# Layer norm, convolution attention and a top-two mixture of GELU experts

A Trainium2 kernel in raw Bass, and a series of changes to it. Each change is traced through the code, then its result is given.

Each engine runs its own program inside one block, and semaphores alone order the engines against each other and against the DMAs. In a loop over 32 token tiles, VectorE normalises rows, PE transposes and projects them, ScalarE and VectorE split the values into bfloat16 high and low halves, and the z logits of each batch but the last go through a softmax. VectorE then picks two experts per token, and a list loop of eight steps turns the choices into gather indices, with ScalarE scaling one-hots, PE accumulating them and `listmm_done` releasing the double-buffered one-hot slots. Convolution units are started early in that loop: `convolve` on PE raises `conv_done` and `evacuate` on ScalarE raises `aoevac_done`. Expert tiles then gather rows, apply the two weight layers with GELU between them, and carry the remaining convolution units.

## The inputs

The reference program's inputs, by name, type and shape:

~~~text
L0_attn_x: float32 [4, 1024, 256]
L0_attn_W_A: float32 [16, 256]
L0_attn_W_V: float32 [256, 256]
L0_attn_W_O: float32 [256, 256]
L0_attn_b_O: float32 [256]
L0_ffn_router_w: float32 [8, 256]
L0_ffn_w1: float32 [8, 1024, 256]
L0_ffn_w2: float32 [8, 256, 1024]
~~~

## The kernel

This version passes the check below. Parts that the changes do not touch are left out, as marked.

~~~python
from contextlib import ExitStack
import concourse.bass as bass
from concourse import mybir
F32 = mybir.dt.float32
BF16 = mybir.dt.bfloat16
I32 = mybir.dt.int32
U32 = mybir.dt.uint32
ALU = mybir.AluOpType
ACT = mybir.ActivationFunctionType
AX = mybir.AxisListType
P = 128
B, S, D = 4, 1024, 256
NH, HD = 16, 16
NE, H = 8, 1024
TOK = B * S
NT = TOK // P
NJ = S // P
KD = D // P
KH = H // P
NP = NE + NH + D
TS = 256
NTILE = (2 * TOK) // TS + NE - 1
NCOL = NTILE * TS // P
ROW = D + NE
PADROWS = 2 * P
NZ = S + P
HG = NH // NJ
NU = B * NJ
LEAD = 3
SH = 6
MAYBE = NU + NJ - SH
LN = ((0, 4), (4, 8), (8, 16), (16, 24), (24, 32))
NPS = 4
LATE0 = 24
PIECE = 1024
NPIECE = NE * 2 * KD * H // PIECE
NSTG = 4
ON_POOL = NPIECE - 2
NB_E = 8
SCALE = float(HD) ** -0.5
EPS = 1e-5
C_ID, C_P, C_EW, C_S, C_PAD = 0, 128, 129, 137, 137 + NTILE
C_F = C_PAD + NCOL
C_UT, C_ONE, C_IR, C_IA = 0, 128, 256, 384
C_B = C_IA + NCOL
def build(nc, x, routerT, waT, wvT, woT, b_o, w1T, w2T, const_f, const_b, zeros, out):
# ... lines 47 to 52 left out
    with ExitStack() as ctx:
        xn_dram = nc.dram_tensor("xn_table", [TOK + PADROWS, ROW], F32).ap()
        z_dram = nc.dram_tensor("z_reversed", [B, NJ, HG, 2, NZ], BF16).ap()
        v_dram = nc.dram_tensor("v_halves", [B, P, 2 * NH * NJ * HD], BF16).ap()
# ... lines 57 to 59 left out
        def sb(name, shape, dt, zone=None):
            size = 4 if dt in (F32, I32, U32) else 2
            for n in shape[1:]:
                size *= n
            c = cursor if zone is None else zone
            t = nc.alloc_sbuf_tensor_at(name, shape, dt, offset=c[0])
            c[0] += (size + 31) // 32 * 32
            return t
# ... lines 68 to 142 left out
        bank = [ctx.enter_context(nc.psum_tensor(f"bank{i}", [P, 512], F32)) for i in range(4)]
        psz = ctx.enter_context(nc.psum_tensor("bank45", [P, 2, 512], F32))
        bank6 = ctx.enter_context(nc.psum_tensor("bank6", [P, 512], F32))
        bank7 = ctx.enter_context(nc.psum_tensor("bank7", [P, 512], F32))
# ... lines 147 to 156 left out
        def sems(text):
            return [ctx.enter_context(nc.semaphore(n)) for n in text.split()]
# ... lines 159 to 178 left out
        V_SLOT = (0, 1, 2, 1)
        def w_piece(c):
            m, e, f = c // (NPIECE // 2), c % (NPIECE // 2) // 2, c % 2
            s = stage[:, c % NSTG, :]
            if m == 0:
                return w1s[:, e, 0, f], w1s[:, e, 1, f], s, w1_v[e, f]
            half = w2s[:, e, f * KH // 2:(f + 1) * KH // 2]
            return half[:, :, 0:D], half[:, :, D:2 * D], s.rearrange("p (c d) -> p c d", d=D), w2_v[e, f]
        def piece_at(t):
            return 3 * (t // 4) + t % 4 if t % 4 < 3 else None
        def acc_before(n, b, j):
            if isinstance(n, int):
                return 2 * n + min(max(n - NJ + SH, 0), NU) // 2
            return 20 * b + 2 * j + (j - NJ + SH) // 2
        def for_tiles(eng, run):
            def units(n, b, j):
                conv = (b, j + SH) if j + SH < NJ else (b + 1, j + SH - NJ)
                proj = (conv[0] - 1, conv[1])
                if isinstance(n, int):
                    conv, proj = conv if n + SH < NU else None, proj if 0 <= n + SH - NJ < NU else None
                run(n, b, j, conv, proj)
            for n in range(NJ):
# ... lines 201 to 204 left out
            for n in range(NU - NJ, MAYBE):
                units(n, n // NJ, n % NJ)
            used = eng.value_load(tei[0:1, NTILE:NTILE + 1], min_val=2 * TOK // TS, max_val=NTILE)
            for n in range(MAYBE, NTILE):
                with eng.If(used > n):
                    units(n, n // NJ, n % NJ)
        block = ctx.enter_context(nc.Block())
        @block.sync
        def _(sp):
            sp.dma_start(xw[:, 0:NJ // 2, :], x_b[0, :, 0:NJ // 2]).then_inc(x_in[0], 16)
            sp.dma_start(cf[:, :], const_f).then_inc(const_in, 16)
            sp.dma_start(xw[:, NJ // 2:NJ, :], x_b[0, :, NJ // 2:NJ]).then_inc(x_in[4], 16)
            sp.dma_start(wcat[:, :, 0:NE], routerT.rearrange("(k p) n -> p k n", p=P)).then_inc(w_in, 16)
            sp.dma_start(wcat[:, :, NE:NE + NH], waT.rearrange("(k p) n -> p k n", p=P)).then_inc(w_in, 16)
            sp.dma_start(wcat[:, :, NE + NH:NP], wvT.rearrange("(k p) n -> p k n", p=P)).then_inc(w_in, 16)
            sp.dma_start(xw[:, NJ:2 * NJ, :], x_b[1]).then_inc(x_in[1], 16)
            sp.dma_start(cb[:, :], const_b).then_inc(const_in, 16)
            sp.dma_start(xw[:, 2 * NJ:3 * NJ, :], x_b[2]).then_inc(x_in[2], 16)
            sp.dma_start(xw[:, 3 * NJ:4 * NJ, :], x_b[3]).then_inc(x_in[3], 16)
            sp.dma_start(xn_dram[TOK:TOK + PADROWS, :], zeros).then_inc(pads_out, 16)
            sp.dma_start(out[TOK:TOK + PADROWS, :], zeros[:, 0:D]).then_inc(x_out, 16)
            def rows_out(b):
                sp.wait_ge(xn_done, NJ * (b + 1))
                sp.dma_start(xn_rows[b, :, :, 0:D], xw[:, NJ * b:NJ * (b + 1), :]).then_inc(xn_out, 16)
            def z_write(b):
                sp.wait_ge(zsplit_done, b + 1)
                sp.dma_start(z_dram[b].rearrange("u h l s -> (u h) l s"), zhl[:, :, :]).then_inc(z_out, 16)
            def v_write(b):
                sp.wait_ge(post_done, NJ * (b + 1))
                sp.dma_start(v_dram[b], vb[V_SLOT[b]][:, :, :, :, :].rearrange("p l h j d -> p (l h j d)")
                             ).then_inc(v_out[b - 1], 16)
            rows_out(0)
            for b in range(B):
                if b + 1 < B:
                    rows_out(b + 1)
                if b >= 1:
                    z_write(b - 1)
                    if b == 1:
                        v_write(b)
            sp.wait_ge(whi_done, NPIECE - 2)
            v_write(2)
            v_write(3)
            sp.wait_ge(gates_done, 1)
            sp.dma_start(xn_w8[:, :, D:ROW], t8[:, :, :]).then_inc(w8_out, 16)
            def toeplitz(u, b, j):
                src = z_dram[b, j]
                src = bass.AP(src.tensor, src.offset, [[1, P], [NZ, HG * 2], [1, S]])
                sp.dma_start(tz[:, j % 2].rearrange("p h l s -> p (h l) s"), src).then_inc(T_in[j % 2], 16)
            def reload(b, j, last):
                sp.wait_ge(conv_done, NJ * b + j + 1)
                if j + 2 < NJ:
                    toeplitz(NJ * b + j + 2, b, j + 2)
                elif not last:
                    toeplitz(NJ * b + j + 2, b + 1, j + 2 - NJ)
                if j == NJ - 1 and not last:
                    sp.dma_start(vb[0][:, :, :, :, :].rearrange("p l h j d -> p (l h j d)"),
                                 v_dram[b + 1]).then_inc(v_in, 16)
            sp.wait_ge(wlo_done, ON_POOL)
            sp.wait_ge(wlast_done, NPIECE - ON_POOL)
            sp.wait_ge(z_out, 16 * (B - 1))
            toeplitz(0, 0, 0)
# ... lines 266 to 269 left out
            for b in range(B - 1):
                sp.wait_ge(v_out[b], 16)
            sp.wait_ge(list_done, 1)
            sp.wait_ge(z_out, 16 * B)
# ... lines 274 to 285 left out
        def _(pool):
            nc.gpsimd.memset(held[:, :], 0.0).then_inc(held_done, 1)
            nc.gpsimd.memset(zhl[:, :, S:NZ], 0.0).then_inc(zpad_done, 1)
            for c in range(ON_POOL):
                hi, lo, s, _src = w_piece(c)
                pool.wait_ge(whi_done, c + 1)
                nc.gpsimd.tensor_tensor(lo, s, hi, ALU.subtract).then_inc(wlo_done, 1)
            def hold(i, n):
                if not isinstance(n, int):
                    nc.gpsimd.tensor_tensor(held[:, i:i + 1], held[:, 4:5], held[:, 4:5], ALU.add)
            def gather(n, s, si):
                nc.gpsimd.tensor_copy(idxs[:, si, :], idt[:, bass.ds(2 * n, 2)]).then_inc(idx_done, 1)
                pool.wait_ge(idx_done, n + 1)
                hold(0, n)
                for m in range(2):
                    nc.gpsimd.indirect_dma_start(
                        out=xs[:, s, m, :], out_offset=None, in_=xn_dram[:, :],
                        in_offset=bass.IndirectOffsetOnAxis(ap=idxs[:, si, m:m + 1], axis=0),
                    ).then_inc(g_in[s], 16)
# ... lines 305 to 325 left out
            def add_rows(b, j, before):
                pool.wait_ge(at_done, NJ * b + j + 1)
                pool.wait_ge(acc_out, 16 * before)
                hold(3, b)
                k = (j - 1) % 4
                nc.gpsimd.dma_start(out_pair[(NJ // 2) * b + j // 2], at[:, k:k + 2, :],
                                    accum_op=ALU.add).then_inc(acc_out, 16)
            pool.wait_ge(const_in, 32)
            for u in range(2 * NT // NB_E):
# ... lines 335 to 350 left out
        def _(a):
            def load_piece(c):
                if c >= NSTG:
                    a.wait_ge(wlo_done, c - NSTG + 1)
                _hi, _lo, s, src = w_piece(c)
                a.dma_start(s, src).then_inc(
                    stage_in[c % NSTG], 16)
            def split_hi(c):
                hi, _lo, s, _src = w_piece(c)
                a.wait_ge(stage_in[c % NSTG], 16 * (c // NSTG + 1))
                nc.scalar.activation(hi, s, ACT.Copy).then_inc(whi_done, 1)
            def std_of(g):
                lo, hi = LN[g]
                a.wait_ge(aggr_done, hi)
                nc.scalar.activation(std[:, lo:hi], mv[:, lo:hi, 1], ACT.Sqrt,
                                     bias=eps[:, :]).then_inc(std_done, 1)
            def turned_in(t):
                a.wait_ge(tp_done, t + 1)
                if t >= 2:
                    a.wait_ge(proj_done, t - 1)
                nc.scalar.activation(xnT[:, t % 2].rearrange("p k n -> p (k n)"), ps_t[t % 2][:, 0:D],
                                     ACT.Copy).then_inc(xnT_done, 1)
            def z_exp(b):
                a.wait_ge(zneg_done, b + 1)
                if b >= 1:
                    a.wait_ge(zsplit_done, b)
                nc.scalar.activation(ez[:, ::-1], psz[0:NH, :, :].rearrange("p a n -> p (a n)"), ACT.Exp,
                                     bias=zst[:, 1:2], scale=SCALE,
                                     accum_out=zst[:, 2:3]).then_inc(zexp_done, 1)
            def z_hi(b):
                a.wait_ge(zrec_done, b + 1)
                if b >= 1:
                    a.wait_ge(z_out, 16 * b)
                nc.scalar.activation(zhl[:, 0, 0:S], ez[:, :], ACT.Copy,
                                     scale=zst[:, 3:4]).then_inc(zhi_done, 1)
            def evacuate(n, b, j):
                a.wait_ge(conv_done, n + 1)
                if j == 0 and not (isinstance(b, int) and b == 0):
                    a.wait_ge(aocur_done, b)
                dst = ao_acc[:, :, HG * HD * j:HG * HD * (j + 1)].rearrange("p i (h d) -> p h i d", h=HG)
                nc.scalar.activation(dst, ps_c.rearrange("p (h i d) -> p h i d", h=HG, d=HD),
                                     ACT.Copy).then_inc(aoevac_done, 1)
            a.wait_ge(eps_done, 1)
            a.wait_ge(x_in[4], 16)
            for c in range(NSTG - 1):
                load_piece(c)
            std_of(0)
            turned_in(0)
            std_of(1)
            for t in range(NT):
                b, j = t // NJ, t % NJ
                if t + 1 < NT:
                    turned_in(t + 1)
                c = piece_at(t)
                if c is not None:
                    split_hi(c)
                    if c >= 1:
                        load_piece(c + 2)
                a.wait_ge(proj_done, t + 1)
                if j == 0 and b == 3:
                    a.wait_ge(v_out[0], 16)
                nc.scalar.activation(vb[V_SLOT[b]][:, 0, :, j, :],
                                     ps_p[t % NPS][:, NE + NH:NP].rearrange("p (h d) -> p h d", h=NH),
                                     ACT.Copy).then_inc(vhi_done, 1)
                if j == 2 and b >= 1:
                    z_exp(b - 1)
                if j == 5 and b >= 1:
                    z_hi(b - 1)
                if j == 0 and b + 2 < len(LN):
                    std_of(b + 2)
            a.wait_ge(xn_out, 16 * B)
            for c in range(LATE0, NPIECE):
                split_hi(c)
                if c + 2 < NPIECE:
                    load_piece(c + 2)
                if c == LATE0:
                    a.wait_ge(rsub_done, 1)
                    nc.scalar.activation(prob[:, :, :], prob[:, :, :], ACT.Exp).then_inc(route_exp, 1)
            for u in range(2 * NT // NB_E):
                a.wait_ge(oneh_done, u + 1)
                if u >= 2:
                    a.wait_ge(listmm_done, u - 1)
                k = NB_E * (u % 2)
                for i in range(0, NB_E, 2):
                    t = (NB_E * u + i) // 2
                    ins = nc.scalar.activation(oha[:, k + i:k + i + 2, 0, :], ohe[:, k + i:k + i + 2, :],
                                               ACT.Copy, scale=float(t + 1))
                ins.then_inc(tile_part, 1)
                if u == 0:
                    for b in range(B - 1):
                        a.wait_ge(v_out[b], 16)
                if u >= 4 and u % 2 == 0:
                    evacuate(u // 2 - 2, 0, u // 2 - 2)
            evacuate(LEAD - 1, 0, LEAD - 1)
            z_exp(B - 1)
            z_hi(B - 1)
            def x_hi(n):
                a.wait_ge(xtp_done, n + 1)
                nc.scalar.activation(xT[:, 0].rearrange("p k n -> p (k n)"), ps_x[:, :],
                                     ACT.Copy).then_inc(xhi_done, 1)
            def tile(n, b, j, conv, proj):
                for q in range(4):
                    a.wait_ge(g1_done, 4 * n + q + 1)
                    if not (isinstance(n, int) and n == 0 and q < 2):
                        a.wait_ge(glo_done, 4 * n + q - 1)
                    nc.scalar.activation(act[:, q % 2, :], ps_h[q][:, :], ACT.Gelu)
                    nc.scalar.activation(gh[:, 2 * q:2 * q + 2, :].rearrange("p c n -> p (c n)"), ps_h[q][:, :],
                                         ACT.Gelu).then_inc(gelu_done, 1)
                if not isinstance(n, int) or n + 1 < NTILE:
                    x_hi(n + 1)
                if proj:
                    turned(*proj)
                if conv:
                    evacuate(n + SH, *conv)
                if isinstance(n, int) and n == 0:
                    a.wait_ge(wo_in, 32)
# ... lines 467 to 471 left out
            def turned(b, j):
                a.wait_ge(aotp_done, NJ * b + j + 1)
                nc.scalar.activation(aoT[:, :, ::-1], ps_ot.rearrange("p (k n) -> p k n", k=KD),
                                     ACT.Copy).then_inc(aoT_done, 1)
            for j in range(LEAD, SH - 1):
                evacuate(j, 0, j)
            a.wait_ge(list_done, 1)
            x_hi(0)
            evacuate(SH - 1, 0, SH - 1)
            for_tiles(a, tile)
        @block.tensor
        def _(pe):
            def turn(t):
                pe.wait_ge(xn_done, t + 1)
                if t >= 2:
                    pe.wait_ge(xnT_done, t - 1)
                for k in range(KD):
                    ins = nc.tensor.transpose(ps_t[t % 2][:, k * P:(k + 1) * P],
                                              xw[:, t, k * P:(k + 1) * P], ident)
                ins.then_inc(tp_done, 1)
            def z_turn(b):
                pe.wait_ge(lg_done, NJ * (b + 1))
                if b >= 1:
                    pe.wait_ge(zexp_done, b)
                for j in range(NJ):
                    ins = nc.tensor.transpose(psz[0:NH, j // 4, (j % 4) * P:(j % 4 + 1) * P],
                                              lg[:, NJ * b + j, NE:NE + NH], ident)
                ins.then_inc(ztp_done, 1)
            pe.wait_ge(const_in, 32)
            pe.wait_ge(w_in, 48)
            turn(0)
            for t in range(NT):
                if t + 1 < NT:
                    turn(t + 1)
                pe.wait_ge(xnT_done, t + 1)
                if t >= NPS:
                    pe.wait_ge(post_done, t - NPS + 1)
                for k in range(KD):
                    ins = nc.tensor.matmul(ps_p[t % NPS][:, 0:NP], xnT[:, t % 2, k, :], wcat[:, k, :],
                                           start=(k == 0), stop=(k == KD - 1))
                ins.then_inc(proj_done, 1)
                if t % NJ == 0 and t > 0:
                    z_turn(t // NJ - 1)
            z_turn(B - 1)
            def convolve(n, b, j):
                pe.wait_ge(T_in[j % 2], 16 * (NJ // 2 * b + j // 2) + 16)
                if j == 0 and not (isinstance(b, int) and b == 0):
                    pe.wait_ge(v_in, 16 * b)
                if not (isinstance(n, int) and n == 0):
                    pe.wait_ge(aoevac_done, n)
                for h in range(HG):
                    for k in range(NJ):
                        for tl, vl in ((0, 0), (0, 1), (1, 0)):
                            v = vb[0][:, vl, HG * j + h, 0:NJ - k, :]
                            ins = nc.tensor.matmul(ps_c[:, h * P + k * HD:(h + 1) * P],
                                                   tz[:, j % 2, h, tl, (NJ - 1 - k) * P:(NJ - k) * P],
                                                   v.rearrange("p j d -> p (j d)"),
                                                   start=(k == 0 and tl + vl == 0),
                                                   stop=(k == NJ - 1 and tl == 1), skip_group_check=True)
                ins.then_inc(conv_done, 1)
            pe.wait_ge(mask_done, 1)
            pe.wait_ge(post_done, NT)
            prefix_t = prefix[:, :, :].rearrange("p e t -> p t e")
            nc.tensor.matmul(ps_cnt, cb[:, C_ONE:C_ONE + P], prefix[:, :, NT - 1],
                             start=True, stop=True).then_inc(cnt_done, 1)
            nc.tensor.matmul(ps_rank.rearrange("p (t e) -> p t e", e=NE), cb[:, C_ONE:C_ONE + P], prefix_t,
                             start=True, stop=False)
            nc.tensor.matmul(ps_rank, cb[:, C_UT:C_UT + P], maskb[:, :, :].rearrange("p t e -> p (t e)"),
                             start=False, stop=True).then_inc(cnt_done, 1)
            for u in range(2 * NT // NB_E):
                pe.wait_ge(tile_part, u + 1)
                pe.wait_ge(row_part, u + 1)
                for i in range(NB_E):
                    s = NB_E * (u % 2) + i
                    ins = nc.tensor.matmul(ps_list, ohr[:, s, :], oha[:, s].rearrange("p v c -> p (v c)"),
                                           start=(u == 0 and i == 0), stop=(NB_E * u + i == 2 * NT - 1),
                                           skip_group_check=True)
                ins.then_inc(listmm_done, 1)
                if u >= 3 and u % 2 == 1:
                    convolve(u // 2 - 1, 0, u // 2 - 1)
            def x_turn(n, s, k):
                pe.wait_ge(g_in[s], 32 * k + 32)
                if not (isinstance(n, int) and n == 0):
                    pe.wait_ge(xlo_done, n)
                for k in range(KD):
                    for m in range(2):
                        ins = nc.tensor.transpose(ps_x[:, k * TS + m * P:k * TS + (m + 1) * P],
                                                  xs[:, s, m, k * P:(k + 1) * P], ident)
                ins.then_inc(xtp_done, 1)
            def turn_out(b, j):
                if j == 0:
                    pe.wait_ge(aocur_done, b + 1)
                else:
                    pe.wait_ge(at_done, NJ * b + j)
                for c in range(KD):
                    ins = nc.tensor.transpose(ps_ot[:, c * P:(c + 1) * P], ao[:, j, c * P:(c + 1) * P], ident)
                ins.then_inc(aotp_done, 1)
            def project_out(b, j):
                pe.wait_ge(aoT_done, NJ * b + j + 1)
                for c in range(KD):
                    ins = nc.tensor.matmul(ps_o, aoT[:, c, :], wo[:, c, :], start=(c == 0), stop=(c == KD - 1))
                ins.then_inc(wo_done, 1)
            def tile(n, b, j, conv, proj):
                e = pe.value_load(tei[0:1, bass.ds(n, 1)], min_val=0, max_val=NE - 1)
                pe.wait_ge(xlo_done, n + 1)
                for q in range(4):
                    if q == 3:
                        pe.wait_ge(gelu_done, 4 * n + 1)
                    elif not (isinstance(n, int) and n == 0):
                        pe.wait_ge(gelu_done, 4 * n if q == 0 else 4 * n + q - 3)
                    for c in (2 * q, 2 * q + 1):
                        o = ps_h[q][:, (c % 2) * TS:(c % 2 + 1) * TS]
# ... lines 584 to 612 left out
            pe.wait_ge(wlo_done, ON_POOL)
            pe.wait_ge(wlast_done, NPIECE - ON_POOL)
            for j in range(LEAD, SH - 1):
                convolve(j, 0, j)
# ... lines 617 to 622 left out
        def _(v):
            def stats(t):
                if t % NJ == 0:
                    v.wait_ge(x_in[t // NJ], 16)
                elif t == NJ // 2:
                    v.wait_ge(x_in[4], 16)
                nc.vector.bn_stats(st[:, t % NJ, :], xw[:, t, :]).then_inc(stats_done, 1)
                v.wait_ge(stats_done, t + 1)
                nc.vector.bn_aggr(mv[:, t, :], st[:, t % NJ, :]).then_inc(aggr_done, 1)
            def norm(t):
                for g, (lo, hi) in enumerate(LN):
                    if t == lo:
                        v.wait_ge(std_done, g + 1)
                        nc.vector.reciprocal(rstd[:, lo:hi], std[:, lo:hi]).then_inc(rstd_done, 1)
                        v.wait_ge(rstd_done, g + 1)
                nc.vector.tensor_scalar(xw[:, t, :], xw[:, t, :], mv[:, t, 0:1], rstd[:, t:t + 1],
                                        ALU.subtract, ALU.mult).then_inc(xn_done, 1)
            def post(t):
                slot = vb[V_SLOT[t // NJ]]
                v.wait_ge(vhi_done, t + 1)
                nc.vector.tensor_copy(lg[:, t, :], ps_p[t % NPS][:, 0:NE + NH]).then_inc(lg_done, 1)
                nc.vector.tensor_tensor(slot[:, 1, :, t % NJ, :],
                                        ps_p[t % NPS][:, NE + NH:NP].rearrange("p (h d) -> p h d", h=NH),
                                        slot[:, 0, :, t % NJ, :], ALU.subtract).then_inc(post_done, 1)
            def z_max(b):
                v.wait_ge(ztp_done, b + 1)
                nc.vector.tensor_reduce(zst[:, 0:1], psz[0:NH, :, :].rearrange("p a n -> p (a n)"), AX.X,
                                        ALU.max).then_inc(zmax_done, 1)
                v.wait_ge(zmax_done, b + 1)
                nc.vector.tensor_scalar(zst[:, 1:2], zst[:, 0:1], -SCALE, None, ALU.mult).then_inc(zneg_done, 1)
            def z_scale(b):
                v.wait_ge(zexp_done, b + 1)
                nc.vector.reciprocal(zst[:, 3:4], zst[:, 2:3]).then_inc(zrec_done, 1)
            def z_low(b):
                v.wait_ge(zhi_done, b + 1)
                if b == 0:
                    v.wait_ge(zpad_done, 1)
                nc.vector.scalar_tensor_tensor(zhl[:, 1, 0:S], ez[:, :], zst[:, 3:4], zhl[:, 0, 0:S],
                                               ALU.mult, ALU.subtract).then_inc(zsplit_done, 1)
            nc.vector.memset(eps[:, :], EPS).then_inc(eps_done, 1)
            nc.vector.memset(first[:, :, :], 1.0).then_inc(first_done, 1)
            v.wait_ge(first_done, 1)
            nc.vector.memset(first[:, :, 0:1], 0.0).then_inc(first_done, 1)
            for lo, hi in LN[0:2]:
                for t in range(lo, hi):
                    stats(t)
                for t in range(lo, hi):
                    norm(t)
            for t in range(NJ, 2 * NJ):
                stats(t)
            for t in range(NT):
                b, j = t // NJ, t % NJ
                if b + 1 < B:
                    norm(t + NJ)
                post(t)
                if b + 2 < B:
                    stats(t + 2 * NJ)
                if b >= 1:
                    if j == 1:
                        z_max(b - 1)
                    if j == 4:
                        z_scale(b - 1)
                    if j == 6:
                        z_low(b - 1)
            done = [0]
            def step(ins):
                done[0] += 1
                ins.then_inc(route, 1)
                v.wait_ge(route, done[0])
            def wide(col):
                return col.unsqueeze(2).to_broadcast([P, NT, NE])
            v.wait_ge(lg_done, NT)
            c = [c32[:, i, :] for i in range(4)]
            step(nc.vector.tensor_reduce(c[0], lg[:, :, 0:NE], AX.X, ALU.max))
            nc.vector.tensor_tensor(prob[:, :, :], lg[:, :, 0:NE], wide(c[0]), ALU.subtract).then_inc(rsub_done, 1)
            v.wait_ge(route_exp, 1)
            step(nc.vector.tensor_reduce(c[1], prob[:, :, :], AX.X, ALU.add))
            step(nc.vector.reciprocal(c[2], c[1]))
            step(nc.vector.tensor_tensor(prob[:, :, :], prob[:, :, :], wide(c[2]), ALU.mult))
            ew = cf[:, C_EW:C_EW + NE].unsqueeze(1).to_broadcast([P, NT, NE])
            left = prob
            for oh in (oh1, oh2):
                step(nc.vector.tensor_reduce(c[0], left[:, :, :], AX.X, ALU.max))
                step(nc.vector.tensor_tensor(oh[:, :, :], left[:, :, :], wide(c[0]), ALU.is_equal))
                step(nc.vector.tensor_tensor(oh[:, :, :], oh[:, :, :], ew, ALU.mult))
                step(nc.vector.tensor_reduce(c[1], oh[:, :, :], AX.X, ALU.max))
                step(nc.vector.tensor_tensor(oh[:, :, :], oh[:, :, :], wide(c[1]), ALU.is_equal))
                if oh is oh1:
                    step(nc.vector.scalar_tensor_tensor(t8[:, :, :], oh1[:, :, :], -2.0, prob[:, :, :],
                                                        ALU.mult, ALU.add))
                    left = t8
            both = rank[:, :, :].rearrange("p t e -> p (t e)")
            both_te = both.rearrange("p (e t) -> p t e", e=NE)
            step(nc.vector.tensor_tensor(both_te, oh1[:, :, :], oh2[:, :, :], ALU.add))
            v.wait_ge(first_done, 2)
            step(nc.vector.tensor_tensor_scan(prefix[:, :, :].rearrange("p e t -> p (e t)"),
                                              first[:, :, :].rearrange("p e t -> p (e t)"),
                                              both, 0.0, ALU.mult, ALU.add))
            nc.vector.tensor_copy(maskb[:, :, :], both_te).then_inc(mask_done, 1)
            nc.vector.tensor_tensor(t8[:, :, :], both_te, prob[:, :, :], ALU.mult).then_inc(gates_done, 1)
            v.wait_ge(cnt_done, 1)
            e = [e8[:, i, :] for i in range(6)]
            step(nc.vector.tensor_scalar(e8i[:, 0, :], ps_cnt, float(TS - 1), None, ALU.add))
            step(nc.vector.tensor_scalar(e8i[:, 1, :], e8i[:, 0, :], 8, None, ALU.arith_shift_right))
            step(nc.vector.tensor_copy(e[0], e8i[:, 1, :]))
            step(nc.vector.memset(e[1], 1.0))
            step(nc.vector.tensor_tensor_scan(e[2], e[1], e[0], 0.0, ALU.mult, ALU.add))
            step(nc.vector.tensor_tensor(e[3], e[2], e[0], ALU.subtract))
            step(nc.vector.tensor_scalar(e[4], e[3], float(TS), None, ALU.mult))
            v.wait_ge(cnt_done, 2)
            step(nc.vector.tensor_tensor(rank[:, :, :], ps_rank.rearrange("p (t e) -> p t e", e=NE),
                                         e[4].unsqueeze(1).to_broadcast([P, NT, NE]), ALU.add))
            for i, oh in enumerate((oh1, oh2)):
                step(nc.vector.tensor_tensor(oh[:, :, :], oh[:, :, :], rank[:, :, :], ALU.mult))
                step(nc.vector.tensor_reduce(posf[:, :, i], oh[:, :, :], AX.X, ALU.add))
            pf, pi = (z[:, :, :].rearrange("p t a -> p (t a)") for z in (posf, posi))
            step(nc.vector.tensor_copy(pi, pf))
            step(nc.vector.tensor_scalar(pi, pi, 7, None, ALU.arith_shift_right))
            step(nc.vector.tensor_copy(colA[:, :], pi))
            step(nc.vector.scalar_tensor_tensor(colR[:, :], colA[:, :], -float(P), pf, ALU.mult, ALU.add))
            def one_hots(u):
                if u >= 2:
                    v.wait_ge(listmm_done, u - 1)
                k, s = NB_E * u, NB_E * (u % 2)
                nc.vector.tensor_tensor(ohe[:, s:s + NB_E, :],
                                        cb[:, C_IA:C_IA + NCOL].unsqueeze(1).to_broadcast([P, NB_E, NCOL]),
                                        colA[:, k:k + NB_E].unsqueeze(2).to_broadcast([P, NB_E, NCOL]),
                                        ALU.is_equal)
                nc.vector.tensor_tensor(ohr[:, s:s + NB_E, :],
                                        cb[:, C_IR:C_IR + P].unsqueeze(1).to_broadcast([P, NB_E, P]),
                                        colR[:, k:k + NB_E].unsqueeze(2).to_broadcast([P, NB_E, P]),
                                        ALU.is_equal).then_inc(oneh_done, 1)
            for u in range(2 * NT // NB_E):
                one_hots(u)
                if u == 1:
                    for c in range(ON_POOL, NPIECE):
                        hi, lo, s, _src = w_piece(c)
                        v.wait_ge(whi_done, c + 1)
                        nc.vector.tensor_tensor(lo, s, hi, ALU.subtract).then_inc(wlast_done, 1)
                    step(nc.vector.memset(ge9[:, :, 0:1], 1.0))
                    step(nc.vector.memset(ge9[:, :, NE:NE + 1], 0.0))
                    step(nc.vector.tensor_tensor(
                        ge9[:, :, 1:NE], cf[:, C_S:C_S + NTILE].unsqueeze(2).to_broadcast([P, NTILE, NE - 1]),
                        e8[:, 2, 0:NE - 1].unsqueeze(1).to_broadcast([P, NTILE, NE - 1]), ALU.is_ge))
                    step(nc.vector.tensor_tensor(teoh[:, :, :], ge9[:, :, 0:NE], ge9[:, :, 1:NE + 1], ALU.subtract))
                    step(nc.vector.tensor_reduce(tef[:, :], ge9[:, :, 1:NE], AX.X, ALU.add))
                    step(nc.vector.tensor_copy(tei[:, 0:NTILE], tef[:, :]))
                    step(nc.vector.tensor_copy(tei[:, NTILE:NTILE + 1], e8[:, 2, NE - 1:NE]))
            v.wait_ge(listmm_done, 2 * NT // NB_E)
            step(nc.vector.tensor_copy(idf[:, :, :].rearrange("p v c -> p (v c)"), ps_list))
            step(nc.vector.scalar_tensor_tensor(idf[:, 1, :], idf[:, 0, :], float(P), idf[:, 1, :],
                                                ALU.mult, ALU.add))
            step(nc.vector.tensor_scalar(idf[:, 0, :], idf[:, 0, :], 0.0, None, ALU.is_equal))
            step(nc.vector.tensor_tensor(idf[:, 0, :], idf[:, 0, :], cf[:, C_PAD:C_PAD + NCOL], ALU.mult))
            step(nc.vector.tensor_tensor(idf[:, 1, :], idf[:, 1, :], idf[:, 0, :], ALU.add))
            nc.vector.tensor_scalar(idt[:, :], idf[:, 1, :], -float(P), None, ALU.add).then_inc(list_done, 1)
            z_max(B - 1)
            z_scale(B - 1)
            z_low(B - 1)
            def x_lo(n):
                v.wait_ge(xhi_done, n + 1)
                nc.vector.tensor_tensor(xT[:, 1].rearrange("p k n -> p (k n)"), ps_x[:, :],
                                        xT[:, 0].rearrange("p k n -> p (k n)"), ALU.subtract).then_inc(xlo_done, 1)
            def gates(n, s, k):
                v.wait_ge(g_in[s], 32 * k + 32)
                nc.vector.tensor_tensor(g8[:, :, :], xs[:, s, :, D:ROW],
                                        teoh[:, bass.ds(n, 1), :].to_broadcast([P, 2, NE]),
                                        ALU.mult).then_inc(g8_done, 1)
                v.wait_ge(g8_done, n + 1)
                nc.vector.tensor_reduce(gate[:, :], g8[:, :, :], AX.X, ALU.add).then_inc(gate_done, 1)
            def rows(b, j):
                v.wait_ge(wo_done, NJ * b + j + 1)
                nc.vector.tensor_tensor(at[:, j % 4, :], ps_o, bo[:, :], ALU.add).then_inc(at_done, 1)
            def tile(n, b, j, conv, proj):
                if proj and proj[1] == 0:
                    v.wait_ge(aoevac_done, n + SH)
                    nc.vector.tensor_copy(ao[:, :, :], ao_acc[:, :, :]).then_inc(aocur_done, 1)
                for q in range(4):
                    v.wait_ge(gelu_done, 4 * n + q + 1)
                    nc.vector.tensor_tensor(gl[:, 2 * q:2 * q + 2, :].rearrange("p c n -> p (c n)"),
                                            act[:, q % 2, :],
                                            gh[:, 2 * q:2 * q + 2, :].rearrange("p c n -> p (c n)"),
                                            ALU.subtract).then_inc(glo_done, 1)
                more = not isinstance(n, int) or n + 1 < NTILE
                if more:
                    x_lo(n + 1)
# ... lines 809 to 812 left out
                for m in range(2):
# ... lines 814 to 818 left out
                    nc.vector.scalar_tensor_tensor(y[:, m, :], ps_y[m][:, 0:D], gate[:, m:m + 1], yt[:, m, :],
                                                   ALU.mult, ALU.add).then_inc(y_done, 1)
                    if m == 0 and proj and not conv:
                        rows(*proj)
# ... lines 823 to 827 left out
def kernel(**inputs):
# ... lines 829 to 845 left out
    def laid(a, *order):
        a = np.asarray(a)
        return np.ascontiguousarray(a.transpose(order) if order else a)
# ... lines 849 to 862 left out
    args = [nc.dram_tensor(n, a.shape, mb.dt.from_np(a.dtype), kind="ExternalInput").ap() for n, a in arrays.items()]
    args.append(nc.dram_tensor("out", (TOK + PADROWS, D), F32, kind="ExternalOutput").ap())
# ... lines 865 to 868 left out
~~~

## The check

Each version is built for the chip and then run in the instruction-level simulator with its race detector on. The run must end, and the outputs must be finite and agree with the reference within bounds. A version can fail by a data race (a PSUM bank conflict among them), a semaphore race, a deadlock, NaN or inf, wrong values, a read of memory that it has not written, or a refusal by the build. The simulator fills memory that was never written with NaN and refuses most reads of bytes that still belong to an earlier tile.

## Change 1, to the kernel above

~~~diff
--- before.py
+++ after.py
@@ -759,15 +759,16 @@
                         hi, lo, s, _src = w_piece(c)
                         v.wait_ge(whi_done, c + 1)
                         nc.vector.tensor_tensor(lo, s, hi, ALU.subtract).then_inc(wlast_done, 1)
-                    step(nc.vector.memset(ge9[:, :, 0:1], 1.0))
-                    step(nc.vector.memset(ge9[:, :, NE:NE + 1], 0.0))
-                    step(nc.vector.tensor_tensor(
-                        ge9[:, :, 1:NE], cf[:, C_S:C_S + NTILE].unsqueeze(2).to_broadcast([P, NTILE, NE - 1]),
-                        e8[:, 2, 0:NE - 1].unsqueeze(1).to_broadcast([P, NTILE, NE - 1]), ALU.is_ge))
-                    step(nc.vector.tensor_tensor(teoh[:, :, :], ge9[:, :, 0:NE], ge9[:, :, 1:NE + 1], ALU.subtract))
-                    step(nc.vector.tensor_reduce(tef[:, :], ge9[:, :, 1:NE], AX.X, ALU.add))
-                    step(nc.vector.tensor_copy(tei[:, 0:NTILE], tef[:, :]))
-                    step(nc.vector.tensor_copy(tei[:, NTILE:NTILE + 1], e8[:, 2, NE - 1:NE]))
+            z_max(B - 1)
+            step(nc.vector.memset(ge9[:, :, 0:1], 1.0))
+            step(nc.vector.memset(ge9[:, :, NE:NE + 1], 0.0))
+            step(nc.vector.tensor_tensor(
+                ge9[:, :, 1:NE], cf[:, C_S:C_S + NTILE].unsqueeze(2).to_broadcast([P, NTILE, NE - 1]),
+                e8[:, 2, 0:NE - 1].unsqueeze(1).to_broadcast([P, NTILE, NE - 1]), ALU.is_ge))
+            step(nc.vector.tensor_tensor(teoh[:, :, :], ge9[:, :, 0:NE], ge9[:, :, 1:NE + 1], ALU.subtract))
+            step(nc.vector.tensor_reduce(tef[:, :], ge9[:, :, 1:NE], AX.X, ALU.add))
+            step(nc.vector.tensor_copy(tei[:, 0:NTILE], tef[:, :]))
+            step(nc.vector.tensor_copy(tei[:, NTILE:NTILE + 1], e8[:, 2, NE - 1:NE]))
             v.wait_ge(listmm_done, 2 * NT // NB_E)
             step(nc.vector.tensor_copy(idf[:, :, :].rearrange("p v c -> p (v c)"), ps_list))
             step(nc.vector.scalar_tensor_tensor(idf[:, 1, :], idf[:, 0, :], float(P), idf[:, 1, :],
@@ -776,7 +777,6 @@
             step(nc.vector.tensor_tensor(idf[:, 0, :], idf[:, 0, :], cf[:, C_PAD:C_PAD + NCOL], ALU.mult))
             step(nc.vector.tensor_tensor(idf[:, 1, :], idf[:, 1, :], idf[:, 0, :], ALU.add))
             nc.vector.tensor_scalar(idt[:, :], idf[:, 1, :], -float(P), None, ALU.add).then_inc(list_done, 1)
-            z_max(B - 1)
             z_scale(B - 1)
             z_low(B - 1)
             def x_lo(n):
~~~

The change moves the `ge9`, `teoh`, `tef` and `tei` steps from the `u == 1` branch to after the `one_hots` loop, and puts `z_max(B - 1)` ahead of them instead of after `list_done`. Two things are to be checked: whether every read of `tei` and `teoh` is ordered after their later writes, and whether `z_max(B - 1)` overwrites `zst[:, 0:2]` only after `z_exp(B - 2)` has read it.

The seven moved calls all go through `step`, which waits on `route` after each one, and `one_hots` writes neither `cf` nor `e8`. They are complete before VectorE reaches `v.wait_ge(listmm_done, 2 * NT // NB_E)`. `gates` reads `teoh` later in the same program. ScalarE waits for `list_done`, raised by the `idt` write after those steps, ahead of `for_tiles(a, tile)`. SP waits for it too, after its `v_out` waits, and Pool waits for it before its first `gather`, which reads `idt`, so Pool's tiles follow it as well. On PE, `convolve(4, 0, 4)` waits for `aoevac_done` 4. The fourth count is `evacuate(3, 0, 3)`, behind `z_hi(B - 1)`, which needs `zrec_done` 4 from `z_scale(B - 1)`, issued after `list_done`. PE's tiles carry units from `SH` on, so their `tei` loads follow too.

`z_exp(2)` reads `zst[:, 1:2]` as its bias and raises `zexp_done` to 3. `z_max(3)` starts at `ztp_done` 4, whose last count is `z_turn(3)`, and that waits for `zexp_done` 3. Column 0 is read only inside `z_max`. `z_turn(3)` precedes PE's list loop and needs `lg_done` 32 from `post` calls already made, so the earlier `z_max` waits on nothing behind it.

Verdict: it passes the check.

Result: the version passed the check.

## Change 2, to the kernel above

~~~diff
--- before.py
+++ after.py
@@ -439,8 +439,8 @@
                 if u == 0:
                     for b in range(B - 1):
                         a.wait_ge(v_out[b], 16)
-                if u >= 4 and u % 2 == 0:
-                    evacuate(u // 2 - 2, 0, u // 2 - 2)
+                if u >= 2 and u % 2 == 0:
+                    evacuate(u // 2 - 1, 0, u // 2 - 1)
             evacuate(LEAD - 1, 0, LEAD - 1)
             z_exp(B - 1)
             z_hi(B - 1)
~~~

The change makes ScalarE call `evacuate(u // 2 - 1, ...)` at `u` = 2, 4 and 6 in the list loop, in place of `evacuate(u // 2 - 2, ...)` at 4 and 6. Two things are to be checked: whether the `conv_done` count each `evacuate` awaits is reachable with the `tile_part` increments issued before it, and whether `aoevac_done` counts each unit below `LEAD` exactly once.

ScalarE's list loop raises `tile_part` once per `u` and then makes that step's evacuation. At `u` = 2 the count is 3, and `evacuate(0, 0, 0)` runs `a.wait_ge(conv_done, n + 1)`, a wait for 1. In its list loop PE calls `convolve` only under `if u >= 3 and u % 2 == 1`, so `convolve(0, 0, 0)` stands after the list matmuls of `u` = 3, behind a wait for `tile_part` 4. ScalarE raises that fourth count at `u` = 3, past the evacuation.

ScalarE thus waits for PE's `conv_done`, and PE waits for ScalarE's `tile_part`. `listmm_done` cannot pass 3, so VectorE stops in `one_hots(5)`, which needs 4.

The calls at 2, 4 and 6 name units 0, 1 and 2, and `evacuate(LEAD - 1, 0, LEAD - 1)` names unit 2 again. `aoevac_done` would hold 4 after three units, so `convolve(4, 0, 4)` could overwrite `ps_c` before unit 3 was read. That second fault lies beyond `u` = 6; the circle closes at `u` = 2, and the run cannot end.

Verdict: it deadlocks.

Result: the version deadlocked.

~~~text
DeadlockException: Deadlock detected!
simulate(): machine quiescent with 18 timeline(s) still parked — deadlock:
  core 0 I-14870: parked on SemWait { wait: SyncWait { sync_type: semaphore, id: 160, ant_name: Some("listmm_done"), wait_mode: sem_ge_imm, wait_value: Some(4), wait_reg: None }, receive_overhead_ns: 7 }
  core 0 I-14871: parked on DeviceAcquire { device: Engine { engine: DVE, component: WAIT_STAGE }, role: OTHER, parts: DeviceParts { mask: 65535, mode: 0 } }
  core 0 I-14873: parked on DeviceAcquire { device: Engine { engine: DVE, component: WAIT_STAGE }, role: OTHER, parts: DeviceParts { mask: 65535, mode: 0 } }
  core 0 I-14874: parked on DeviceAcquire { device: Engine { engine: DVE, component: WAIT_STAGE }, role: OTHER, parts: DeviceParts { mask: 65535, mode: 0 } }
[cut]
~~~

## Change 3, to the kernel above

~~~diff
--- before.py
+++ after.py
@@ -26,10 +26,10 @@
 NZ = S + P
 HG = NH // NJ
 NU = B * NJ
-LEAD = 3
+LEAD = 4
 SH = 6
 MAYBE = NU + NJ - SH
-LN = ((0, 4), (4, 8), (8, 16), (16, 24), (24, 32))
+LN = ((0, 4), (4, 8), (8, 16), (16, 32))
 NPS = 4
 LATE0 = 24
 PIECE = 1024
~~~

The change raises `LEAD` from 3 to 4 and merges the last two `LN` groups into `(16, 32)`, leaving all loops as they are. Two things are to be checked: whether the `convolve` and `evacuate` calls still cover every unit below `SH` once and in order, and whether `aggr_done` can reach the 32 that `std_of(3)` awaits before `norm(16)` needs `std_done` at 4.

PE's list loop calls `convolve` at `u` = 3, 5 and 7 for units 0, 1 and 2, and `range(LEAD, SH - 1)` now holds only 4. ScalarE evacuates units 0 and 1 in its loop, then `evacuate(LEAD - 1, 0, LEAD - 1)` is unit 3 and waits for `conv_done` 4. PE has counted 3, and its `convolve(4, 0, 4)` waits for `aoevac_done` 4 against a count of 2. Units 2 and 3 are mishandled, but this stands after the loop over 32 tiles.

Inside that loop, `LN` has four entries, so `b + 2 < len(LN)` calls `std_of(3)` at `t` = 8, and it waits for `aggr_done` 32. VectorE has done `stats` 0 to 15 before its loop and `stats(t + 2 * NJ)` for `t` = 0 to 7, which makes 24. At `t` = 8 it first calls `norm(16)`, the start of group 3, which waits for `std_done` 4. The missing eight `stats` follow that wait, and `std_done` 4 comes only from `std_of(3)`. Each engine holds what the other awaits, so this earlier deadlock is the one met.

Verdict: it deadlocks.

Result: the version deadlocked.

~~~text
DeadlockException: Deadlock detected!
simulate(): machine quiescent with 30 timeline(s) still parked — deadlock:
  core 0 I-131: parked on SemWait { wait: SyncWait { sync_type: semaphore, id: 133, ant_name: Some("xn_done"), wait_mode: sem_ge_imm, wait_value: Some(24), wait_reg: None }, receive_overhead_ns: 0 }
  core 0 I-1395: parked on SemWait { wait: SyncWait { sync_type: semaphore, id: 130, ant_name: Some("aggr_done"), wait_mode: sem_ge_imm, wait_value: Some(32), wait_reg: None }, receive_overhead_ns: 8 }
  core 0 I-1397: parked on DeviceAcquire { device: Engine { engine: Activation, component: WAIT_STAGE }, role: OTHER, parts: DeviceParts { mask: 65535, mode: 0 } }
[cut]
~~~
